# A change to a kernel

A Trainium2 kernel in raw Bass. Each change is traced through the code before it is run; then its result is given, and at the end why.

## The inputs

From the reference program:

~~~python
kernel_name = 'mk_gnn_preln_d1_gnn_r8_ca77dd'
_drawn_inputs = setup_inputs
def setup_inputs(seed: int=0):
    np.random.seed(seed)
    _w = jnp.asarray
    def _rec_inputs():
        import jax
        import jax.numpy as jnp
        _gk = jax.random.key(seed)
        x = -0.000202 + 1 * jax.random.normal(jax.random.fold_in(_gk, 1), (6250, 128), jnp.float32)
        src = jax.random.randint(jax.random.fold_in(_gk, 2), (200000,), 0, 6250, jnp.int32)
        dst = jnp.minimum((6250 * jax.random.uniform(jax.random.fold_in(_gk, 3), (200000,)) ** 2.0).astype(jnp.int32), 49999)
        _o = jnp.argsort(dst, stable=True)
        src = src[_o]
        dst = dst[_o]
        edge_attr_20 = jax.random.uniform(jax.random.fold_in(_gk, 11), (200000, 20), jnp.float32, 0.0, 1)
        edge_weight1 = jax.random.uniform(jax.random.fold_in(_gk, 13), (200000, 1), jnp.float32, 0.0, 1)
        return (x, src, dst, edge_attr_20, edge_weight1)
    x, src, dst, edge_attr_20, edge_weight1 = _rec_inputs()
    def _L0_gnn_setup():
        import jax, jax.numpy as jnp
        import numpy as np
        N_ATOMS = 6250
        N_PAIRS = 200000
        F = 128
        NF = 128
        RBF = 20
        LOG2 = float(np.log(2.0))
        def shifted_softplus(x):
            return jax.nn.softplus(x) - LOG2
        key = jax.random.key(seed)
        ks = jax.random.split(key, 12)
        inv = lambda n: 1.0 / np.sqrt(n)
        return {'atomic_embedding': jax.random.normal(ks[0], (N_ATOMS, F), jnp.float32), 'pair_indices': jax.random.randint(ks[1], (2, N_PAIRS), 0, N_ATOMS, jnp.int32), 'f_ij': jax.random.uniform(ks[2], (N_PAIRS, RBF), jnp.float32), 'f_ij_cutoff': jax.random.uniform(ks[3], (N_PAIRS, 1), jnp.float32), 'W_in': jax.random.normal(ks[4], (F, NF), jnp.float32) * inv(F), 'W_f1': jax.random.normal(ks[5], (RBF, NF), jnp.float32) * inv(RBF), 'b_f1': jnp.zeros((NF,), jnp.float32), 'W_f2': jax.random.normal(ks[6], (NF, NF), jnp.float32) * inv(NF), 'b_f2': jnp.zeros((NF,), jnp.float32), 'W_o1': jax.random.normal(ks[7], (NF, F), jnp.float32) * inv(NF), 'b_o1': jnp.zeros((F,), jnp.float32), 'W_o2': jax.random.normal(ks[8], (F, F), jnp.float32) * inv(F), 'b_o2': jnp.zeros((F,), jnp.float32)}
    _L0_gnn_all = _L0_gnn_setup()
    _L0_gnn_in = {k: v for k, v in _L0_gnn_all.items() if k in ('W_in', 'W_f1', 'b_f1', 'W_f2', 'b_f2', 'W_o1', 'b_o1', 'W_o2', 'b_o2')}
    del _L0_gnn_all
    return {'x': x, 'src': src, 'dst': dst, 'edge_attr_20': edge_attr_20, 'edge_weight1': edge_weight1, 'L0_gnn_W_in': _L0_gnn_in['W_in'], 'L0_gnn_W_f1': _L0_gnn_in['W_f1'], 'L0_gnn_b_f1': _L0_gnn_in['b_f1'], 'L0_gnn_W_f2': _L0_gnn_in['W_f2'], 'L0_gnn_b_f2': _L0_gnn_in['b_f2'], 'L0_gnn_W_o1': _L0_gnn_in['W_o1'], 'L0_gnn_b_o1': _L0_gnn_in['b_o1'], 'L0_gnn_W_o2': _L0_gnn_in['W_o2'], 'L0_gnn_b_o2': _L0_gnn_in['b_o2']}
def setup_inputs(seed=0):
    import zlib
    import numpy as np
    out = dict(_drawn_inputs(seed))
    spreads = {'L0_gnn_b_f1': (0.0, 0.1),
     'L0_gnn_b_f2': (0.0, 0.1),
     'L0_gnn_b_o1': (0.0, 0.1),
     'L0_gnn_b_o2': (0.0, 0.1)}
    factors = {}
    for name, (base, spread) in spreads.items():
        noise = np.random.default_rng([zlib.crc32(name.encode()), seed]).standard_normal(out[name].shape)
        drawn = base * np.exp(spread * noise) if base else spread * noise
        out[name] = jnp.asarray(drawn.astype(out[name].dtype))
    for name, factor in factors.items():
        out[name] = (out[name] * factor).astype(out[name].dtype)
    return out
~~~

## The kernel

This version passes the check below. Parts that the changes do not touch are left out, as marked.

~~~python
from contextlib import ExitStack
import math
import concourse.bass as bass
from concourse import mybir
P = 128
T = 4
# ... lines 7 to 17 stand in the diff
    N, F = x.shape
    E, RBF = edge_attr.shape
    NCH = -(-E // CE)
# ... lines 21 to 23 left out
    G = -(-NCH // P)
    rows_of = [min(P, NCH - g * P) for g in range(G)]
    NB = -(-N // P)
    NLAST = N - (NB - 1) * P
    NQ = -(-NB // 4)
    EB = 3
# ... lines 30 to 33 left out
    NU = NCH // U
    NPE = NU * len(ON_PE)
# ... lines 36 to 42 stand in the diff
    dst_rows = nc.dram_tensor("dst_rows", (NCH, CE), bf16, kind="Internal").ap()
    ctx = ExitStack()
    with ctx:
        def sb(name, shape, dt=fp32):
            return ctx.enter_context(nc.sbuf_tensor(name, shape, dt))
        def sem(name):
            return ctx.enter_context(nc.semaphore(name))
        def high_half(words):
            return words.bitcast(bf16).rearrange("p (n two) -> p n two", two=2)[:, :, 1]
        ident = sb("ident", [P, P])
        ones = sb("ones", [P, P])
        ones_bf = sb("ones_bf", [P, P], bf16)
# ... lines 55 to 61 stand in the diff
        w_in = sb("w_in", [P, F])
        KA = T * RBF
# ... lines 64 to 73 left out
        bf2_mid = sb("bf2_mid", [P, F], bf16)
# ... lines 75 to 81 stand in the diff
        rstd = sb("rstd", [P, NB])
# ... lines 83 to 102 stand in the diff
        dst_rel = region5[:, G * CE // 2:G * CE].bitcast(bf16).rearrange("p (g e) -> p g e", g=G)
        payload = region5[:, 0:2 * T * PC].rearrange("p (h t c) -> p h t c", h=2, t=T)
# ... lines 105 to 108 left out
        region6 = sb("region6", [P, max(ZB * F, 4 * EB * F) + G * 2 * P])
# ... lines 110 to 118 stand in the diff
        spread = sb("spread", [P, G])
        src_col = sb("src_col", [P, G * P, T])
# ... lines 121 to 123 left out
        base_row = sb("base_row", [1, G * P], i32)
# ... lines 125 to 134 stand in the diff
        rank_max = sb("rank_max", [P, 1])
        attr = sb("attr", [P, 4, T * RBF])
        dst_b = sb("dst_b", [P, 4, CE], bf16)
        src_b = sb("src_b", [P, 4, CE], i16)
        xwin = sb("xwin", [P, 4, F])
# ... lines 140 to 152 stand in the diff
        s_chunks = [sem("src_loaded"), sem("dst_loaded"), sem("cutoff_loaded")]
# ... lines 154 to 162 left out
        s_tr = sem("hT_in_psum")
# ... lines 164 to 186 left out
        s_attr = [sem(f"attr_loaded{k}") for k in range(4)]
# ... lines 188 to 192 left out
        s_scat = [sem(f"scattered{t}") for t in range(T)]
        s_aTp = sem("attrT_in_psum")
        s_aT = sem("attrT_ready")
        s_hp = sem("hidden_in_psum")
# ... lines 197 to 199 left out
        s_h = sem("hidden_ready")
# ... lines 201 to 207 stand in the diff
        s_idx = sem("targets_ready")
        s_xgp = sem("xg_in_psum")
        s_xg = sem("xg_ready")
        s_fp = sem("filter_in_psum")
        s_msg = sem("message_ready")
        s_sp = sem("sums_in_psum")
        s_s = sem("sums_ready")
# ... lines 215 to 217 left out
        s_binps = sem("binned_in_psum")
        s_binned = sem("binned_ready")
        s_node = sem("in_node_ready")
        s_dense = sem("node_sums_in_psum")
        s_accT = sem("node_sums_added")
# ... lines 223 to 248 left out
        def known(c):
            return type(c) is int
        def on_pe(u, k):
            return k % U in ON_PE and (not known(u) or 0 <= u * U + k < NU * U)
        def exists(u, k):
            return not known(u) or 0 <= u * U + k < NCH
        def pool_chunk(u, k):
            return exists(u, k) and not on_pe(u, k)
        def pe_until(u, k):
            if known(u):
                return sum(1 for c in range(min(u * U + k + 1, NU * U)) if c % U in ON_PE)
            q, r = divmod(k, U)
            return (u + q) * len(ON_PE) + sum(1 for n in ON_PE if n <= r)
        def pool_until(u, k):
            if known(u):
                return max(0, min(u * U + k + 1, NCH)) - pe_until(u, k)
            q, r = divmod(k, U)
            return (u + q) * (U - len(ON_PE)) + (r + 1 - sum(1 for n in ON_PE if n <= r))
        def wait(eng, semaphore, value):
            if not known(value) or value > 0:
                eng.wait_ge(semaphore, value)
        def after(eng, semaphore, u, k):
            wait(eng, semaphore, u * U + k + 1)
        def after_slot(eng, semaphores, u, k):
            if not known(u) or u * U + k >= 0:
                wait(eng, semaphores[k % 4], (u * (U // 4) + k // 4 + 1) * 16)
        def src_rows_until(u, k):
            if known(u):
                return sum(1 for c in range(k % 4, u * U + k + 1, 4) if c % U not in ON_PE or c >= NU * U)
            q, r = divmod(k, U)
# ... lines 279 to 296 stand in the diff
            for u in range(FIRST_PEELED):
                for k in range(U):
                    step(u, k)
# ... lines 300 to 306 stand in the diff
            for i in range(-2, 6):
                step(i, i % 4)
# ... lines 309 to 315 stand in the diff
        def past(eng, semaphore, c, per=1):
            if not known(c) or c >= 0:
                eng.wait_ge(semaphore, c * per + per)
        def past_slot(eng, semaphores, c, slot, dmas=1):
            if not known(c) or c >= 0:
                eng.wait_ge(semaphores[slot], (c - slot) * (4 * dmas) + 16 * dmas)
# ... lines 322 to 330 left out
        def _(sp):
# ... lines 332 to 388 left out
            def edge_rows(c):
# ... lines 390 to 395 stand in the diff
                    if exists(u, n):
# ... lines 397 to 399 left out
                        sp.dma_start(attr[:, slot, :], edge_rows(c).rearrange("(p t) k -> p (t k)", t=T)).then_inc(s_attr[slot], 16)
                        after(sp, s_oh, u, n - 4)
# ... lines 402 to 408 stand in the diff
                    if exists(u, n):
# ... lines 410 to 412 left out
                        if known(u) and u * U + n == 0:
# ... lines 414 to 419 stand in the diff
                after_parts()
                def step(i, m):
                    c, slot = i + 2, (m + 2) % 4
# ... lines 423 to 429 stand in the diff
                        sp.sem_inc(s_sp_go, 1)
# ... lines 431 to 436 stand in the diff
# ... lines 437 to 445 left out
        def _(pool):
# ... lines 447 to 468 left out
            def scatter(t, slot):
                pool.sem_inc(s_go, 1)
                nc.gpsimd.indirect_dma_start(
                    out=acc[t], out_offset=bass.IndirectOffsetOnAxis(ap=target[:, slot, t:t + 1], axis=0),
                    in_=summed[:, slot, t * F:(t + 1) * F], in_offset=None,
                    compute_op=ALU.add).then_inc(s_scat[t], 16)
            def hybrid_scatters():
                def step(u, k):
                    n = k - 1
                    if pool_chunk(u, n):
                        wait(pool, s_idx, pool_until(u, n))
                        wait(pool, s_s, pool_until(u, n))
                        for t in range(T):
                            wait(pool, s_scat[t], 16 * (pool_until(u, n) - 1))
# ... lines 483 to 522 left out
        def _(act):
# ... lines 524 to 564 left out
            def softplus(z, a, steps, value):
                nc.scalar.activation(a, z, ACT.Abs).then_inc(steps[0], 1)
                act.wait_ge(steps[0], value)
# ... lines 568 to 587 stand in the diff
                        after(act, s_hp, u, n)
# ... lines 589 to 593 left out
                    if exists(u, n):
                        after(act, s_xgp, u, n)
                        after(act, s_msg, u, n - 2)
                        for t in range(T):
# ... lines 598 to 603 stand in the diff
                    if pool_chunk(u, n):
# ... lines 605 to 619 stand in the diff
                        past(act, s_h, c - 2)
                        softplus(hidden_ps, hidden_exp[:, odd, :], (s_size, s_exp, s_log), c + 1)
                    c, slot, odd = i, m, m % 2
                    if there(c):
                        past_slot(act, s_gath, c, slot, T)
                        past(act, s_msg, c - 2)
                        for t in range(T):
# ... lines 627 to 638 stand in the diff
# ... lines 639 to 654 left out
        def _(dve):
            chain = [0]
            def link(ins):
                chain[0] += 1
                ins.then_inc(s_chain, 1)
                dve.wait_ge(s_chain, chain[0])
            V = nc.vector
            V.memset(ones[:, :], 1.0)
            V.memset(attrT[64:96, :, :], 1.0).then_inc(s_ones, 1)
# ... lines 664 to 670 stand in the diff
            link(V.tensor_tensor(row_in_window[:, :], row_in_window[:, :], past_second[:, :], ALU.add))
# ... lines 672 to 674 left out
            V.tensor_scalar(spare_row[:, :], row_no[:, 0:1], float(N), None, ALU.add).then_inc(s_const, 1)
# ... lines 676 to 809 left out
# ... lines 810 to 827 stand in the diff
            def combine(odd):
                V.scalar_tensor_tensor(hidden[:, odd, :], hidden_ps, 0.0, hidden_exp[:, odd, :], ALU.max, ALU.add).then_inc(s_h, 1)
# ... lines 830 to 842 stand in the diff
                        after(dve, s_xgp, u, n - 2)
                        V.tensor_scalar(onehot[0:KW, n % 2, :], dst_b[0:KW, n % 4, :], row_in_window[0:KW, 0:1], None,
                                        ALU.is_equal).then_inc(s_oh, 1)
# ... lines 846 to 851 stand in the diff
                        wait(dve, s_sp, pool_until(u, n - 2))
                        duplicates(u * U + n, n % 4, same[:, n % 2, :])
# ... lines 854 to 878 stand in the diff
                        after(dve, s_msg, u, n)
                        V.tensor_copy(payload[:, h, :, 3 * F:PC], digits[:, bass.ds(kk, 1), :, :].rearrange("p o t d -> p (o t) d"))
                        V.tensor_tensor(middle, whole, top(0), ALU.subtract).then_inc(s_mid, 1)
                        wait(dve, s_mid, kk + 1)
                        V.tensor_tensor(low, middle, top(1), ALU.subtract).then_inc(s_pay, 1)
                    if on_pe(u, k - 2):
# ... lines 885 to 913 stand in the diff
                        past(dve, s_fp, c - 2)
                        combine(odd)
                    c, slot, odd = i, m, m % 2
                    if there(c):
                        past_slot(dve, s_srcb, c, slot)
                        past(dve, s_sp, c - 2)
# ... lines 920 to 936 stand in the diff
            dve.wait_ge(s_res, 1)
            def add_up(q):
                n, h = len(piece(q)) * F, q % 4
                dve.wait_ge(s_ald[h], 16 * T * (q // 4 + 1))
                V.tensor_tensor(acc_sb[:, h, 0, 0:n], acc_sb[:, h, 0, 0:n], acc_sb[:, h, 1, 0:n], ALU.add).then_inc(s_add01, 1)
# ... lines 942 to 979 left out
        def _(pe):
# ... lines 981 to 1047 left out
            for j in range(2 * T):
# ... lines 1049 to 1056 stand in the diff
                ins.then_inc(s_hp, 1)
            def filter_product(odd):
                MM(ps[2], ones_bf[:, :], bf2_parts[:, :, :].rearrange("p t f -> p (t f)"), start=True, stop=False, skip_group_check=True)
                for t in range(T):
                    ins = MM(ps[2][:, t * F:(t + 1) * F], hidden[:, odd, t * P:(t + 1) * P], w_f2[:, :],
                             start=False, stop=(t == T - 1), skip_group_check=True)
# ... lines 1063 to 1108 stand in the diff
                    n = k
                    if exists(u, n):
# ... lines 1111 to 1113 left out
                        for t in range(T):
                            ins = MM(ps[3][:, t * F:(t + 1) * F], onehot[0:KW, n % 2, t * P:(t + 1) * P],
                                     high_half(xwin[0:KW, n % 4, :]), start=True, stop=True)
                        ins.then_inc(s_xgp, 1)
# ... lines 1118 to 1123 stand in the diff
                    if pool_chunk(u, n):
# ... lines 1125 to 1139 stand in the diff
                        past(pe, s_h, c - 1)
                        hidden_product(odd)
                    c, odd = i, m % 2
                    if there(c):
# ... lines 1144 to 1156 stand in the diff
                    n, h = len(piece(q)), q % 2
# ... lines 1158 to 1160 left out
                    for j in range(n):
                        ins = TR(ps[2 + h][:, j * P:(j + 1) * P], total[:, h, j * F:(j + 1) * F], ident[:, :])
                    ins.then_inc(s_tp, 1)
# ... lines 1164 to 1180 left out
def kernel(**inputs):
# ... lines 1182 to 1187 left out
    for name in _INS:
        a = _np.ascontiguousarray(inputs[name])
        arrays[f"in_{name}_dram"] = a
        args.append(nc.dram_tensor(f"in_{name}_dram", a.shape, _mybir.dt.from_np(a.dtype), kind="ExternalInput").ap())
    shape = arrays["in_x_dram"].shape
    args.append(nc.dram_tensor("out_dram", shape, _mybir.dt.float32, kind="ExternalOutput").ap())
# ... lines 1194 to 1196 left out
~~~

## The check

Each version is built for the chip and then run in the instruction-level simulator with its race detector on. The run must end, and the outputs must be finite and agree with the reference within bounds. A version can fail by a data race, a semaphore race, a deadlock, NaN or inf, wrong values, a read of memory that it has not written, or a refusal by the build. The simulator fills memory that was never written with NaN and refuses most reads of bytes that still belong to an earlier tile. The race detector takes semaphore waits and drains, with what follows from them, as order. Queue order serves between TensorE's matmuls and transposes, except in the row-tile case below; on another engine it does not order a compute instruction's write after an earlier compute instruction's read, whatever the distance. It also counts as data races, when nothing orders them, two engines on one PSUM bank and 32-partition quadrant, reads included; two matmuls from different row tiles of one tiling mode into one bank and quadrant; and two Pool instructions in which different Q7 cores both read or both write the same 16 partitions, the cores being counted from each operand's start partition. A wait on an engine's compute instruction covers its earlier compute instructions. Most reads of SBUF or PSUM bytes last written under another tensor's name are refused, padding included.

## Change 1, to the kernel above

~~~diff
--- before.py
+++ after.py
@@ -7,11 +7,13 @@
 CE = P * T
 W = 42
 KW = 3 * W
-U = 8
-ON_PE = (3, 7)
+U = 16
+ON_PE = (3, 7, 11, 15)
 BINS = 16
 CAP = 64
-FIRST_PEELED = 3
+FIRST_PEELED = 2
+SLOTS = 4
+FW = P + 1
 def gnn_kernel(nc, x, src, dst, edge_attr, cutoff, W_in, W_f1, b_f1, W_f2, b_f2, W_o1, b_o1, W_o2, b_o2, out):
     fp32, bf16, fp16, i32, i16 = (mybir.dt.float32, mybir.dt.bfloat16, mybir.dt.float16, mybir.dt.int32, mybir.dt.int16)
     ALU, ACT, AX = mybir.AluOpType, mybir.ActivationFunctionType, mybir.AxisListType
@@ -36,7 +38,8 @@
     NL = NB * P // BINS
     JT = BINS * CAP // P
     PC = 3 * F + 2
-    assert NU >= FIRST_PEELED + 2 and NL <= 512 and NPE % 8 == 0
+    NQU = len(ON_PE)
+    assert NU >= FIRST_PEELED + 2 and NL <= 512 and NPE % 4 == 0 and NQU % SLOTS == 0 and JT == 2 * SLOTS and F == P
     acc = [nc.dram_tensor(f"acc{t}", (ACC_ROWS, F), fp32, kind="Internal").ap() for t in range(T)]
     xw_parts = nc.dram_tensor("xw_parts", (3, N, F), fp32, kind="Internal").ap()
     src_rows = nc.dram_tensor("src_rows", (NCH, CE), i16, kind="Internal").ap()
@@ -55,7 +58,9 @@
         column_no = sb("column_no", [P, P])
         row_no = sb("row_no", [P, 1])
         is_row = sb("is_row", [P, 3])
-        earlier = sb("earlier", [P, P])
+        weight = sb("weight", [P, 1])
+        weight_limit = sb("weight_limit", [P, 1])
+        weight_bits = sb("weight_bits", [P, 1], i32)
         later_bf = sb("later_bf", [P, P], bf16)
         counting = sb("counting", [P, BINS * CAP], fp16)
         spare_row = sb("spare_row", [P, 1])
@@ -75,7 +80,6 @@
         bf2_rest = sb("bf2_rest", [P, F])
         bf2_sum = sb("bf2_sum", [P, F])
         bf2_parts = sb("bf2_parts", [P, T, F], bf16)
-        xs = sb("xs", [P, NB, F])
         stats = sb("stats", [P, NB, 6])
         meanvar = sb("meanvar", [P, NB, 2])
         std = sb("std", [P, NB])
@@ -83,20 +87,25 @@
         region1 = sb("region1", [P, max(3 * G * CE, BINS * NL)])
         chunk_f = region1[:, 0:3 * G * CE].rearrange("p (k g e) -> p k g e", k=3, g=G)
         accT = region1[:, 0:BINS * NL].rearrange("p (b l) -> p b l", b=BINS)
-        region2 = sb("region2", [P, max(NB * F, 4 * T * EB * F, 14 * CE)])
+        pe_src, local_i, bit_i = (region1[:, k * NPE * T:(k + 1) * NPE * T].bitcast(i32).rearrange("p (n t) -> p n t", t=T) for k in range(3))
+        bin_f = region1[:, 3 * NPE * T:4 * NPE * T].rearrange("p (n t) -> p n t", t=T)
+        assert 4 * NPE * T <= G * CE
+        region2 = sb("region2", [P, max(NB * F, 4 * T * EB * F, 14 * CE + 2 * T)])
         normed = region2[:, 0:NB * F].rearrange("p (b f) -> p b f", f=F)
-        hidden_exp, hidden, xg, message, same = (
-            region2[:, k * 2 * CE:(k + 1) * 2 * CE].rearrange("p (h e) -> p h e", h=2) for k in range(5))
-        summed = region2[:, 10 * CE:14 * CE].rearrange("p (s e) -> p s e", s=4)
+        hidden_exp, hidden, xg, same = (
+            region2[:, k * 2 * CE:(k + 1) * 2 * CE].rearrange("p (h e) -> p h e", h=2) for k in range(4))
+        message = region2[:, 14 * CE - 6 * CE:14 * CE - 4 * CE + 2 * T].rearrange("p (h t c) -> p h t c", h=2, t=T)
+        summed = region2[:, 10 * CE + 2 * T:14 * CE + 2 * T].rearrange("p (s e) -> p s e", s=4)
         acc_sb = region2[:, 0:4 * T * EB * F].rearrange("p (h t n) -> p h t n", h=4, t=T)
         region3 = sb("region3", [P, max(2 * G * CE, T * BINS * CAP, T * NPE * BINS // 2)])
         chunk_i = region3[:, 0:2 * G * CE].bitcast(i32).rearrange("p (k g e) -> p k g e", k=2, g=G)
         in_bin = region3[:, 0:T * NPE * BINS // 2].bitcast(bf16).rearrange("p (t n b) -> p t n b", t=T, b=BINS)
         place = region3[:, 0:T * BINS * CAP].bitcast(bf16).rearrange("p (h t n) -> p h t n", h=2, t=T)
         hid_o = region3[:, 0:2 * EB * F].rearrange("p (h n) -> p h n", h=2)
-        region4 = sb("region4", [P, max(2 * 4 * 3 * F, JT * PC, 4 * T * F)])
-        parts = region4[:, 0:2 * 4 * 3 * F].rearrange("p (h k b f) -> p h k b f", h=2, k=3, b=4)
-        binned = region4[:, 0:JT * PC].bitcast(bf16).rearrange("p (h j c) -> p h j c", h=2, j=JT)
+        parts = sb("parts", [P, 2, 3, 4, F])
+        region4 = sb("region4", [P, max(NB * F, SLOTS * JT * PC // 2, 4 * T * F)])
+        xs = region4[:, 0:NB * F].rearrange("p (b f) -> p b f", f=F)
+        binned = region4[:, 0:SLOTS * JT * PC // 2].bitcast(bf16).rearrange("p (h j c) -> p h j c", h=SLOTS, j=JT)
         gathered = region4[:, 0:4 * T * F].rearrange("p (s t f) -> p s t f", s=4, t=T)
         region5 = sb("region5", [P, max(G * CE, 2 * T * PC, 2 * EB * F)])
         src_16 = region5[:, 0:G * CE // 2].bitcast(i16).rearrange("p (g e) -> p g e", g=G)
@@ -110,9 +119,9 @@
         zeros = region6[:, 0:ZB * F]
         diag = region6[:, max(ZB * F, 4 * EB * F):].rearrange("p (g k n) -> p g k n", g=G, k=2)
         total, totalT = (region6[:, k * 2 * EB * F:(k + 1) * 2 * EB * F].rearrange("p (h n) -> p h n", h=2) for k in range(2))
-        region7 = sb("region7", [P, max(2 * 4 * P, 2 * NL, 2 * EB * F)])
+        region7 = sb("region7", [P, max(2 * 4 * P, SLOTS * NL, 2 * EB * F)])
         hT = region7[:, 0:2 * 4 * P].rearrange("p (h n) -> p h n", h=2)
-        in_node = region7[:, 0:2 * NL].bitcast(bf16).rearrange("p (h r l) -> p h r l", h=2, r=2)
+        in_node = region7[:, 0:SLOTS * NL].bitcast(bf16).rearrange("p (q h l) -> p q h l", q=2, h=SLOTS)
         log_o = region7[:, 0:2 * EB * F].rearrange("p (h n) -> p h n", h=2)
         dst_min = sb("dst_min", [P, G])
         dst_max = sb("dst_max", [P, G])
@@ -125,10 +134,6 @@
         widest = sb("widest", [1, 2])
         narrow = sb("narrow", [1, 1])
         in_order = sb("in_order", [1, 1], i32)
-        pe_src = sb("pe_src", [P, NPE, T], i32)
-        local_i = sb("local_i", [P, NPE, T], i32)
-        bit_i = sb("bit_i", [P, NPE, T], i32)
-        bin_f = sb("bin_f", [P, NPE, T])
         digits = sb("digits", [P, NPE, T, 2])
         rank = sb("rank", [P, T, NPE])
         place_col = sb("place_col", [P, NPE, T])
@@ -140,13 +145,12 @@
         dst_now = sb("dst_now", [P, 4, T], i32)
         attrT = sb("attrT", [96, 2, P])
         onehot = sb("onehot", [P, 2, CE], bf16)
-        same_earlier = sb("same_earlier", [P, CE], bf16)
-        n_earlier = sb("n_earlier", [P, 4, T])
         moved = sb("moved", [P, 4, T])
         target = sb("target", [P, 4, T], i32)
         ps_all = ctx.enter_context(nc.psum_tensor("ps", [P, 8, 512], fp32))
         ps = [ps_all[:, i, :] for i in range(8)]
-        attrT_ps, hidden_ps = ps[0], ps[1]
+        attrT_ps, hidden_ps = ps[0], ps[4]
+        sums_ps = ps_all[:, 0:2, P:P + 2 * FW].rearrange("p k (t c) -> p k t c", c=FW)
         binned_ps = ps[5]
         s_xs = [sem(f"x_loaded{k}") for k in range(4)]
         s_w = sem("weights_loaded")
@@ -201,7 +205,8 @@
         s_ones = sem("attrT_ones_ready")
         s_oh = sem("onehot_ready")
         s_same = sem("same_ready")
-        s_first = sem("n_earlier_ready")
+        s_wcol = sem("message_weights_ready")
+        s_last = sem("last_x_reloaded")
         s_go = sem("pool_may_go")
         s_sp_go = sem("sync_may_go")
         s_moved = sem("moved_ready")
@@ -279,18 +284,35 @@
             ours = [n for n in range(k % 4, U, 4) if n not in ON_PE]
             return (u + q) * len(ours) + sum(1 for n in ours if n <= r)
         BINNED_AT = {4: (0,), 5: (1, 2), 6: (3, 4), 7: (5, 6), 8: (7,)}
+        NODES_AT = ((5, 0, (3, 2)), (6, 0, (1, 0)), (7, 1, (3, 2)), (8, 1, (1, 0)))
+        DENSE_AT = ((7, 0), (9, 1))
+        ADDED_AT = ((8, 0), (10, 1))
+        LAST_DENSE = NU * U - U + ON_PE[-1] + DENSE_AT[-1][0]
+        EXTRA = 2 * (SLOTS - 1)
+        def tile_of(kk_slot, i):
+            return (2 * kk_slot + i) % JT
         def binnings(u, k):
             jobs = []
             for off in sorted(BINNED_AT, reverse=True):
                 if (k - off) % U in ON_PE and on_pe(u, k - off):
-                    jobs += [(u, k - off, j) for j in BINNED_AT[off]]
+                    jobs += [(pe_until(u, k - off) - 1, ON_PE.index((k - off) % U) % SLOTS, i) for i in BINNED_AT[off]]
             return jobs
-        def dense_job(u, k):
-            j = (k - 4) % U
-            v = (k - 4 - j) // U - 1
-            if j >= JT or known(u) and not 0 <= u + v < NU:
-                return None
-            return u + v, j
+        def dense_jobs(u, k, table, lag):
+            jobs = []
+            for off, i, *more in sorted(table, reverse=True):
+                if (k - off) % U in ON_PE and on_pe(u, k - off):
+                    jobs.append((pe_until(u, k - off) - 1, ON_PE.index((k - off) % U) % SLOTS, i, *more))
+            if known(u):
+                e = u * U + k - LAST_DENSE - 1 - lag
+                if 0 <= e < EXTRA:
+                    jobs.append((NPE + e // 2, e // 2, e % 2, *[(3, 2, 1, 0) for _ in table[0][2:]]))
+            return jobs
+        def holds(kk, d):
+            return not known(kk) or 0 <= kk - d < NPE
+        def nodes_until(kk, i):
+            if known(kk):
+                return sum(sum(1 for d in range(SLOTS) if holds(q, d)) * (2 if q < kk else i + 1) for q in range(kk + 1))
+            return kk * (2 * SLOTS) + SLOTS * (i + 1) - SLOTS * (SLOTS - 1)
         def hybrid_steps(eng, step):
             for k in (-2, -1):
                 step(0, k)
@@ -300,7 +322,7 @@
             with eng.Fori(0, NU - FIRST_PEELED - 1) as turn:
                 for k in range(U):
                     step(turn + FIRST_PEELED, k)
-            for c in range((NU - 1) * U, max(NCH + 1, NU * U + 4 + JT)):
+            for c in range((NU - 1) * U, max(NCH + 2, LAST_DENSE + EXTRA + 3)):
                 step(c // U, c % U)
         def general_steps(eng, step):
             turns = (NCH - 2 - 6) // 4
@@ -309,7 +331,7 @@
             with eng.Fori(0, turns) as turn:
                 for j in range(4):
                     step(turn * 4 + (6 + j), (6 + j) % 4)
-            for i in range(6 + turns * 4, NCH + 1):
+            for i in range(6 + turns * 4, NCH + 2):
                 step(i, i % 4)
         def there(c):
             return not known(c) or 0 <= c < NCH
@@ -390,6 +412,11 @@
                 if known(c) and c == NCH - 1:
                     return edge_attr[TAIL:E, :]
                 return edge_attr[bass.ds(c * CE, CE), :]
+            def reload_nodes():
+                whole = NB if NLAST == P else NB - 1
+                sp.dma_start(xs[:, 0:whole, :], x[0:whole * P, :].rearrange("(b p) f -> p b f", p=P)).then_inc(s_last, 16)
+                if NLAST < P:
+                    sp.dma_start(xs[0:NLAST, NB - 1, :], x[(NB - 1) * P:N, :]).then_inc(s_last, 16)
             def hybrid_loads():
                 def step(u, k):
                     n, slot = k + 2, (k + 2) % 4
@@ -402,7 +429,7 @@
                         sp.sem_inc(s_sp_go, 1)
                         sp.dma_start(dst_b[:, slot, :], dst_rows[bass.ds(c, 1), :].to_broadcast([P, CE])).then_inc(s_dstb[slot], 16)
                     if pool_chunk(u, n):
-                        wait(sp, s_first, pool_until(u, n - 4))
+                        wait(sp, s_same, pool_until(u, n - 4))
                         sp.sem_inc(s_sp_go, 1)
                         sp.dma_start(src_b[:, slot, :], src_rows[bass.ds(u * U + n, 1), :].to_broadcast([P, CE])).then_inc(s_srcb[slot], 16)
                     n, slot = k + 1, (k + 1) % 4
@@ -414,6 +441,8 @@
                             after_parts()
                         sp.dma_start(xwin[0:KW, slot, :], xw_parts[:, bass.ds(base, W), :]).then_inc(s_xwin[slot], 16)
                 hybrid_steps(sp, step)
+                sp.wait_ge(s_dense, 2 * NPE + EXTRA)
+                reload_nodes()
                 for t in range(T):
                     sp.wait_ge(s_scat[t], 16 * pool_until(NU, NCH))
             def general_loads():
@@ -423,7 +452,7 @@
                     if there(c):
                         past(sp, s_aTp, c - 4)
                         sp.dma_start(attr[:, slot, :], edge_rows(c).rearrange("(p t) k -> p (t k)", t=T)).then_inc(s_attr[slot], 16)
-                        past(sp, s_first, c - 4)
+                        past(sp, s_same, c - 4)
                         sp.sem_inc(s_sp_go, 1)
                         sp.dma_start(src_b[:, slot, :], src_rows[bass.ds(c, 1), :].to_broadcast([P, CE])).then_inc(s_srcb[slot], 16)
                         past_slot(sp, s_gath, c - 4, slot, T)
@@ -431,6 +460,8 @@
                         ends = dst[TAIL:E] if known(c) and c == NCH - 1 else dst[bass.ds(c * CE, CE)]
                         sp.dma_start(dst_now[:, slot, :], ends.rearrange("(p t) -> p t", t=T)).then_inc(s_dnow[slot], 16)
                 general_steps(sp, step)
+                sp.wait_ge(s_xg, NCH)
+                reload_nodes()
                 for t in range(T):
                     sp.wait_ge(s_scat[t], 16 * NCH)
             sp.wait_ge(s_base, 1)
@@ -568,20 +599,15 @@
                 nc.scalar.activation(a, a, ACT.Exp, scale=-1.0).then_inc(steps[1], 1)
                 act.wait_ge(steps[1], value)
                 nc.scalar.activation(a, a, ACT.Ln, bias=1.0).then_inc(steps[2], 1)
-            def take_binned(u, n, j):
-                kk = pe_until(u, n) - 1
-                h = ON_PE.index(n % U)
-                q = n // U
-                wait(act, s_binps, kk * JT + j + 1)
-                wait(act, s_dense, (u + q - 1) * JT + j + 1)
+            def take_binned(kk, h, i):
+                j = tile_of(h, i)
+                wait(act, s_binps, kk * JT + i + 1)
+                before = (h - 1 - j // 2) % SLOTS + 1
+                if holds(kk, SLOTS):
+                    wait(act, s_dense, (kk - before) * 2 + j % 2 + 1)
                 nc.scalar.activation(binned[:, h, j, :], binned_ps[:, 0:PC], ACT.Copy).then_inc(s_binned, 1)
             def hybrid_evacuations():
                 def step(u, k):
-                    n = k + 2
-                    if exists(u, n):
-                        after(act, s_aTp, u, n)
-                        after(act, s_hp, u, n - 2)
-                        nc.scalar.activation(attrT[0:KA, n % 2, :], attrT_ps[0:KA, n % 2 * P:n % 2 * P + P], ACT.Copy).then_inc(s_aT, 1)
                     jobs = binnings(u, k)
                     n = k + 1
                     if exists(u, n):
@@ -598,6 +624,11 @@
                             last = nc.scalar.activation(xg[:, n % 2, t * F:(t + 1) * F], ps[3][:, t * F:(t + 1) * F], ACT.Copy,
                                                         scale=cut_col[:, bass.ds(u * U + n, 1), t])
                         last.then_inc(s_xg, 1)
+                    n = k + 2
+                    if exists(u, n):
+                        after(act, s_aTp, u, n)
+                        after(act, s_hp, u, n - 2)
+                        nc.scalar.activation(attrT[0:KA, n % 2, :], attrT_ps[0:KA, 0:P], ACT.Copy).then_inc(s_aT, 1)
                     for job in jobs[1:]:
                         take_binned(*job)
                     n = k - 1
@@ -605,15 +636,10 @@
                         wait(act, s_sp, pool_until(u, n))
                         for t in range(T):
                             wait(act, s_scat[t], 16 * pool_until(u, n - 4))
-                        nc.scalar.activation(summed[:, n % 4, :], ps[4][:, :], ACT.Copy).then_inc(s_s, 1)
+                        nc.scalar.activation(summed[:, n % 4, :].rearrange("p (k t f) -> p k t f", k=2, t=2), sums_ps[:, :, :, 0:F], ACT.Copy).then_inc(s_s, 1)
                 hybrid_steps(act, step)
             def general_evacuations():
                 def step(i, m):
-                    c = i + 2
-                    if there(c):
-                        past(act, s_aTp, c)
-                        past(act, s_hp, c - 2)
-                        nc.scalar.activation(attrT[0:KA, m % 2, :], attrT_ps[0:KA, m % 2 * P:m % 2 * P + P], ACT.Copy).then_inc(s_aT, 1)
                     c, odd = i + 1, (m + 1) % 2
                     if there(c):
                         past(act, s_hp, c)
@@ -627,12 +653,17 @@
                             last = nc.scalar.activation(xg[:, odd, t * F:(t + 1) * F], gathered[:, slot, t, :], ACT.Copy,
                                                         scale=cut_col[:, bass.ds(c, 1), t])
                         last.then_inc(s_xg, 1)
+                    c = i + 2
+                    if there(c):
+                        past(act, s_aTp, c)
+                        past(act, s_hp, c - 2)
+                        nc.scalar.activation(attrT[0:KA, m % 2, :], attrT_ps[0:KA, 0:P], ACT.Copy).then_inc(s_aT, 1)
                     c, slot = i - 1, (m - 1) % 4
                     if there(c):
                         past(act, s_sp, c)
                         for t in range(T):
                             past(act, s_scat[t], c - 4, 16)
-                        nc.scalar.activation(summed[:, slot, :], ps[4][:, :], ACT.Copy).then_inc(s_s, 1)
+                        nc.scalar.activation(summed[:, slot, :].rearrange("p (k t f) -> p k t f", k=2, t=2), sums_ps[:, :, :, 0:F], ACT.Copy).then_inc(s_s, 1)
                 general_steps(act, step)
             act.wait_ge(s_ones, 1)
             if REPEATED:
@@ -664,7 +695,9 @@
             V.memset(ones_bf[:, :], 1.0)
             dve.wait_ge(s_iota, 3)
             V.tensor_scalar(ident[:, :], column_no[:, :], row_no[:, 0:1], None, ALU.is_equal)
-            V.tensor_scalar(earlier[:, :], column_no[:, :], row_no[:, 0:1], None, ALU.is_lt)
+            link(V.tensor_scalar(weight_bits[:, :], row_no[:, 0:1], -1.0, 127.0 + 63.0, ALU.mult, ALU.add))
+            link(V.tensor_scalar(weight[:, :].bitcast(i32), weight_bits[:, :], 23, None, ALU.logical_shift_left))
+            V.tensor_scalar(weight_limit[:, :], weight[:, :], 2.5, None, ALU.mult)
             V.tensor_scalar(later_bf[:, :], column_no[:, :], row_no[:, 0:1], None, ALU.is_gt)
             V.tensor_scalar(row_in_window[:, :], row_no[:, 0:1], float(W), -float(W), ALU.is_ge, ALU.mult)
             link(V.tensor_scalar(past_second[:, :], row_no[:, 0:1], float(2 * W), -float(W), ALU.is_ge, ALU.mult))
@@ -810,18 +843,17 @@
             dve.wait_ge(s_col, 2 * G)
             if REPEATED:
                 V.memset(cut_col[0:REPEATED // T, NCH - 1, :], 0.0).then_inc(s_cut, 1)
+            dve.wait_ge(s_tr, NQ)
+            V.tensor_copy(message[:, :, :, F:FW].rearrange("p h t o -> p (h t) o"),
+                          weight[:, 0:1].unsqueeze(1).to_broadcast([P, 2 * T, 1])).then_inc(s_wcol, 1)
             def duplicates(c, slot, same_half):
                 V.tensor_tensor(same_half.rearrange("p (t e) -> p t e", t=T),
                                 src_b[:, slot, :].rearrange("p (t e) -> p t e", t=T),
                                 src_col[:, bass.ds(c, 1), :].rearrange("p o t -> p (o t)").unsqueeze(2).to_broadcast([P, T, P]),
                                 ALU.is_equal).then_inc(s_same, 1)
-                for t in range(T):
-                    last = V.scalar_tensor_tensor(same_earlier[:, t * P:(t + 1) * P], src_b[:, slot, t * P:(t + 1) * P],
-                                                  src_col[:, bass.ds(c, 1), t], earlier[:, :],
-                                                  ALU.is_equal, ALU.mult, accum_out=n_earlier[:, slot, t:t + 1])
-                last.then_inc(s_first, 1)
             def move(slot):
-                V.tensor_scalar(moved[:, slot, :], n_earlier[:, slot, :], 0.0, spare_row[:, 0:1], ALU.is_gt, ALU.mult).then_inc(s_moved, 1)
+                V.tensor_scalar(moved[:, slot, :].rearrange("p (k t) -> p k t", k=2), sums_ps[:, :, :, F], weight_limit[:, 0:1],
+                                spare_row[:, 0:1], ALU.is_gt, ALU.mult).then_inc(s_moved, 1)
             def aim(c, slot):
                 V.tensor_tensor(target[:, slot, :], moved[:, slot, :], src_col[:, bass.ds(c, 1), :].rearrange("p o t -> p (o t)"),
                                 ALU.max).then_inc(s_idx, 1)
@@ -830,13 +862,21 @@
             def hybrid_work():
                 def places(u, n, tiles):
                     kk = pe_until(u, n) - 1
-                    h = ON_PE.index(n % U)
+                    h = ON_PE.index(n % U) % 2
                     if tiles[0] == 0:
                         wait(dve, s_binps, (kk - 1) * JT)
                     for t in tiles:
                         V.tensor_scalar(place[:, h, t, :], counting[:, :], place_col[:, bass.ds(kk, 1), t], None,
                                         ALU.is_equal).then_inc(s_place, 1)
                 def step(u, k):
+                    n = k - 2
+                    if pool_chunk(u, n):
+                        wait(dve, s_sp, pool_until(u, n))
+                        move(n % 4)
+                        wait(dve, s_moved, pool_until(u, n))
+                        for t in range(T):
+                            wait(dve, s_scat[t], 16 * pool_until(u, n - 4))
+                        aim(u * U + n, n % 4)
                     n = k + 1
                     if exists(u, n):
                         after_slot(dve, s_dstb, u, n)
@@ -846,6 +886,15 @@
                         after(dve, s_log, u, n)
                         after(dve, s_fp, u, n - 1 - 1)
                         combine(n % 2)
+                    for kk, h, i in dense_jobs(u, k, ADDED_AT, 1):
+                        j = tile_of(h, i)
+                        wait(dve, s_dense, kk * 2 + i + 1)
+                        into = accT[:, 2 * j:2 * j + 2, :]
+                        if known(kk) and kk < SLOTS:
+                            V.tensor_copy(into, ps_all[:, 6:8, 0:NL]).then_inc(s_accT, 1)
+                        else:
+                            wait(dve, s_accT, (kk - SLOTS) * 2 + i + 1)
+                            V.tensor_tensor(into, into, ps_all[:, 6:8, 0:NL], ALU.add).then_inc(s_accT, 1)
                     n = k
                     if pool_chunk(u, n):
                         wait(dve, s_srcb[n % 4], 16 * src_rows_until(u, n))
@@ -854,25 +903,19 @@
                     if exists(u, n):
                         after(dve, s_fp, u, n)
                         after(dve, s_xg, u, n)
+                        filtered = ps[2].rearrange("p (t f) -> p t f", t=T)
+                        gate = xg[:, n % 2, :].rearrange("p (t f) -> p t f", t=T)
                         if on_pe(u, n):
                             kk = pe_until(u, n) - 1
                             wait(dve, s_binps, (kk - 1) * JT)
-                            V.tensor_tensor(payload[:, ON_PE.index(n % U), :, 0:F], ps[2].rearrange("p (t f) -> p t f", t=T),
-                                            xg[:, n % 2, :].rearrange("p (t f) -> p t f", t=T), ALU.mult).then_inc(s_msg, 1)
+                            V.tensor_tensor(payload[:, ON_PE.index(n % U) % 2, :, 0:F], filtered, gate, ALU.mult).then_inc(s_msg, 1)
                             places(u, n, (0, 1))
                         else:
-                            V.tensor_tensor(message[:, n % 2, :], ps[2], xg[:, n % 2, :], ALU.mult).then_inc(s_msg, 1)
-                    if pool_chunk(u, n):
-                        wait(dve, s_first, pool_until(u, n))
-                        move(n % 4)
-                        wait(dve, s_moved, pool_until(u, n))
-                        for t in range(T):
-                            wait(dve, s_scat[t], 16 * pool_until(u, n - 4))
-                        aim(u * U + n, n % 4)
+                            V.tensor_tensor(message[:, n % 2, :, 0:F], filtered, gate, ALU.mult).then_inc(s_msg, 1)
                     n = k - 1
                     if on_pe(u, n):
                         kk = pe_until(u, n) - 1
-                        h = ON_PE.index(n % U)
+                        h = ON_PE.index(n % U) % 2
                         whole, middle, low = (payload[:, h, :, i * F:(i + 1) * F] for i in range(3))
                         def top(i):
                             return payload_high[:, h, :, i * F:(i + 1) * F]
@@ -885,29 +928,29 @@
                         places(u, k - 2, (2,))
                     if on_pe(u, k - 3):
                         places(u, k - 3, (3,))
-                    job = dense_job(u, k)
-                    if job:
-                        v, j = job
-                        wait(dve, s_dense, v * JT + j + 1)
-                        into = accT[:, 2 * j:2 * j + 2, :]
-                        if known(v) and v == 0:
-                            V.tensor_copy(into, ps_all[:, 6:8, 0:NL]).then_inc(s_accT, 1)
-                        else:
-                            V.tensor_tensor(into, into, ps_all[:, 6:8, 0:NL], ALU.add).then_inc(s_accT, 1)
-                    job = dense_job(u, k + 1)
-                    if job:
-                        v, j = job
-                        wait(dve, s_dense, v * JT + j - 1)
-                        for r in range(len(ON_PE)):
-                            wait(dve, s_binned, (v * len(ON_PE) + r) * JT + j + 1)
-                            V.tensor_scalar(in_node[:, j % 2, r, :], counting[:, 0:NL], binned[:, r, j, 3 * F:3 * F + 1],
-                                            binned[:, r, j, 3 * F + 1:PC], ALU.subtract, ALU.is_equal).then_inc(s_node, 1)
+                    for kk, h, i, ages in dense_jobs(u, k, NODES_AT, 0):
+                        j = tile_of(h, i)
+                        wait(dve, s_dense, kk * 2 + i - 1)
+                        for d in ages:
+                            if holds(kk, d):
+                                slot = (h - d) % SLOTS
+                                wait(dve, s_binned, (kk - d) * JT + i + 2 * d + 1)
+                                V.tensor_scalar(in_node[:, i, slot, :], counting[:, 0:NL], binned[:, slot, j, 3 * F:3 * F + 1],
+                                                binned[:, slot, j, 3 * F + 1:PC], ALU.subtract, ALU.is_equal).then_inc(s_node, 1)
                 hybrid_steps(dve, step)
-                dve.wait_ge(s_accT, NU * JT)
+                dve.wait_ge(s_accT, 2 * NPE + EXTRA)
             def general_work():
                 V.memset(accT, 0.0).then_inc(s_accz_T, 1)
                 dve.wait_ge(s_accz_T, 1)
                 def step(i, m):
+                    c, slot = i - 2, (m - 2) % 4
+                    if there(c):
+                        past(dve, s_sp, c)
+                        move(slot)
+                        past(dve, s_moved, c)
+                        for t in range(T):
+                            past(dve, s_scat[t], c - 4, 16)
+                        aim(c, slot)
                     c, odd = i + 1, (m + 1) % 2
                     if there(c):
                         past(dve, s_log, c)
@@ -920,17 +963,13 @@
                         duplicates(c, slot, same[:, odd, :])
                         past(dve, s_fp, c)
                         past(dve, s_xg, c)
-                        V.tensor_tensor(message[:, odd, :], ps[2], xg[:, odd, :], ALU.mult).then_inc(s_msg, 1)
-                        past(dve, s_first, c)
-                        move(slot)
-                        past(dve, s_moved, c)
-                        for t in range(T):
-                            past(dve, s_scat[t], c - 4, 16)
-                        aim(c, slot)
+                        V.tensor_tensor(message[:, odd, :, 0:F], ps[2].rearrange("p (t f) -> p t f", t=T),
+                                        xg[:, odd, :].rearrange("p (t f) -> p t f", t=T), ALU.mult).then_inc(s_msg, 1)
                 general_steps(dve, step)
             payload_high = payload.rearrange("p h t c -> p (h t c)").bitcast(bf16).rearrange(
                 "p (h t c two) -> p h t c two", h=2, t=T, two=2)[:, :, :, :, 1]
             both(dve, lambda: dve.value_load(in_order[0:1, 0:1], min_val=0, max_val=1), hybrid_work, general_work)
+            dve.wait_ge(s_last, 32 if NLAST < P else 16)
             V.tensor_tensor(xs[:, 0:NB - 1, :], xs[:, 0:NB - 1, :],
                             bo2_row[:, :].unsqueeze(1).to_broadcast([P, NB - 1, F]), ALU.add)
             V.tensor_tensor(xs[0:NLAST, NB - 1, :], xs[0:NLAST, NB - 1, :], bo2_row[0:NLAST, :], ALU.add).then_inc(s_res, 1)
@@ -1049,8 +1088,8 @@
                 ranks(j)
             pe.wait_ge(s_rmax, 1)
             TR(ps[7][0:1, 0:P], rank_max[:, 0:1], ident[:, :]).then_inc(s_rmps, 1)
-            def transposed_attr(slot, odd):
-                TR(attrT_ps[0:KA, odd * P:odd * P + P], attr[:, slot, :], ident[:, :]).then_inc(s_aTp, 1)
+            def transposed_attr(slot):
+                TR(attrT_ps[0:KA, 0:P], attr[:, slot, :], ident[:, :]).then_inc(s_aTp, 1)
             def hidden_product(odd):
                 for t in range(T):
                     ins = MM(hidden_ps[:, t * P:(t + 1) * P], w_f1[:, t, :], attrT[0:KA + 1, odd, :], start=True, stop=True)
@@ -1063,46 +1102,40 @@
                 ins.then_inc(s_fp, 1)
             def same_product(odd):
                 for t in range(T):
-                    ins = MM(ps[4][:, t * F:(t + 1) * F], same[:, odd, t * P:(t + 1) * P], message[:, odd, t * F:(t + 1) * F],
-                             start=True, stop=True)
+                    ins = MM(sums_ps[:, t // 2, t % 2, :], same[:, odd, t * P:(t + 1) * P], message[:, odd, t, :], start=True, stop=True)
                 ins.then_inc(s_sp, 1)
             payload_high = payload.rearrange("p h t c -> p (h t c)").bitcast(bf16).rearrange(
                 "p (h t c two) -> p h t c two", h=2, t=T, two=2)[:, :, :, :, 1]
-            def bin_up(u, n, j):
-                kk = pe_until(u, n) - 1
-                h = ON_PE.index(n % U)
-                if j == 0:
+            def bin_up(kk, h, i):
+                j = tile_of(h, i)
+                if i == 0:
                     wait(pe, s_pay, kk + 1)
                     wait(pe, s_place, T * (kk + 1))
-                wait(pe, s_binned, kk * JT + j)
+                wait(pe, s_binned, kk * JT + i)
                 for t in range(T):
-                    ins = MM(binned_ps[:, 0:PC], place[:, h, t, j * P:(j + 1) * P], payload_high[:, h, t, :],
+                    ins = MM(binned_ps[:, 0:PC], place[:, h % 2, t, j * P:(j + 1) * P], payload_high[:, h % 2, t, :],
                              start=(t == 0), stop=(t == T - 1))
                 ins.then_inc(s_binps, 1)
+            def add_nodes(kk, h, i):
+                j = tile_of(h, i)
+                wait(pe, s_node, nodes_until(kk, i))
+                wait(pe, s_accT, kk * 2 + i)
+                ages = [d for d in (3, 2, 1, 0) if holds(kk, d)]
+                for d in ages:
+                    slot = (h - d) % SLOTS
+                    for part in range(3):
+                        for r in range(2):
+                            rows = slice(r * CAP, (r + 1) * CAP)
+                            ins = MM(ps[6 + r][:, 0:NL], binned[rows, slot, j, part * F:(part + 1) * F], in_node[rows, i, slot, :],
+                                     start=(d == ages[0] and part == 0), stop=(d == ages[-1] and part == 2))
+                ins.then_inc(s_dense, 1)
             def hybrid_products():
                 def step(u, k):
-                    n = k + 2
-                    if exists(u, n):
-                        after_slot(pe, s_attr, u, n)
-                        after(pe, s_aT, u, n - 1)
-                        transposed_attr(n % 4, n % 2)
                     n = k + 1
                     if exists(u, n):
                         after(pe, s_aT, u, n)
                         after(pe, s_h, u, n - 1)
                         hidden_product(n % 2)
-                    job = dense_job(u, k)
-                    if job:
-                        v, j = job
-                        wait(pe, s_node, (v * JT + j + 1) * len(ON_PE))
-                        wait(pe, s_accT, v * JT + j)
-                        for h in range(len(ON_PE)):
-                            for i in range(3):
-                                for r in range(2):
-                                    rows = slice(r * CAP, (r + 1) * CAP)
-                                    ins = MM(ps[6 + r][:, 0:NL], binned[rows, h, j, i * F:(i + 1) * F], in_node[rows, j % 2, h, :],
-                                             start=(h == 0 and i == 0), stop=(h == len(ON_PE) - 1 and i == 2))
-                        ins.then_inc(s_dense, 1)
                     jobs = binnings(u, k)
                     for job in jobs[:1]:
                         bin_up(*job)
@@ -1118,6 +1151,15 @@
                         after(pe, s_h, u, n)
                         after(pe, s_msg, u, n - 1)
                         filter_product(n % 2)
+                    n = k + 2
+                    if exists(u, n):
+                        after_slot(pe, s_attr, u, n)
+                        after(pe, s_aT, u, n - 1)
+                        wait(pe, s_s, pool_until(u, n - 4))
+                        wait(pe, s_moved, pool_until(u, n - 4))
+                        transposed_attr(n % 4)
+                    for job in dense_jobs(u, k, DENSE_AT, 0):
+                        add_nodes(*job)
                     for job in jobs[1:]:
                         bin_up(*job)
                     n = k - 1
@@ -1125,15 +1167,13 @@
                         wait(pe, s_same, pool_until(u, n))
                         after(pe, s_msg, u, n)
                         wait(pe, s_s, pool_until(u, n) - 1)
+                        wait(pe, s_moved, pool_until(u, n) - 1)
+                        if exists(u, n + 3):
+                            after(pe, s_aT, u, n + 3)
                         same_product(n % 2)
                 hybrid_steps(pe, step)
             def general_products():
                 def step(i, m):
-                    c, slot, odd = i + 2, (m + 2) % 4, m % 2
-                    if there(c):
-                        past_slot(pe, s_attr, c, slot)
-                        past(pe, s_aT, c - 1)
-                        transposed_attr(slot, odd)
                     c, odd = i + 1, (m + 1) % 2
                     if there(c):
                         past(pe, s_aT, c)
@@ -1144,13 +1184,24 @@
                         past(pe, s_h, c)
                         past(pe, s_msg, c - 1)
                         filter_product(odd)
+                    c, slot = i + 2, (m + 2) % 4
+                    if there(c):
+                        past_slot(pe, s_attr, c, slot)
+                        past(pe, s_aT, c - 1)
+                        past(pe, s_s, c - 4)
+                        past(pe, s_moved, c - 4)
+                        transposed_attr(slot)
                     c, odd = i - 1, (m - 1) % 2
                     if there(c):
                         past(pe, s_same, c)
                         past(pe, s_msg, c)
                         past(pe, s_s, c - 1)
+                        past(pe, s_moved, c - 1)
+                        if there(c + 3):
+                            past(pe, s_aT, c + 3)
                         same_product(odd)
                 general_steps(pe, step)
+            pe.wait_ge(s_wcol, 1)
             both(pe, lambda: pe.value_load(in_order[0:1, 0:1], min_val=0, max_val=1), hybrid_products, general_products)
             for q in range(NPC + 2):
                 if q < NPC:
~~~

### Trace

1. The diff in its order.
- Constants: U 8→16, ON_PE four slots, FIRST_PEELED 2, SLOTS 4, FW 129.
- Asserts: NPE, JT and F conditions.
- SBUF: `earlier` goes; `weight`, `weight_limit`, `weight_bits` come.
- `xs` moves into region4; pe_src, local_i, bit_i, bin_f move into region1; `message` and `summed` shift in region2; `parts` gets its own tensor; region7 grows.
- PSUM: `hidden_ps` goes to bank 4; `sums_ps` takes banks 0 and 1, columns 128 to 385; `attrT_ps` keeps bank 0, columns 0 to 127.
- Semaphores: `s_first` goes; `s_wcol` and `s_last` come.
- Schedules: NODES_AT, DENSE_AT, ADDED_AT, EXTRA; loop tails to at least NCH + 2.
- SP: waits on `s_same` for src_b, and reloads xs.
- ACT: `take_binned` over four slots; attrT copy later in the step; summed reads `sums_ps`.
- DVE: weights, the message weight column, `move` reading PSUM at n = k-2, new accT and in_node jobs.
- PE: transposes later, `same_product` with 129 columns, `add_nodes`.

2. Sizes. N=6250 gives NB=49, NLAST=106, NL=392. E=200000 gives NCH=391, G=4. U=16 gives NU=24, NPE=96, JT=8, PC=386. The asserts hold: 24 ≥ 4, 96%4=0, 4%4=0, 8=2·4, F=128, and 4·96·4=1536 ≤ 2048. In region2, message runs from 4096 to 5128, which is 1032 = 2·4·129 elements, and summed runs from 5128 to 7176, the region's size. `binned` needs 4·8·386/2 = 6176 floats, and region4 holds 6272. Region4 plus parts total 9344 floats, where xs plus the old region4 took 6272+3088=9360. Region7 grows by about 2 KiB while four [P,96,4] tensors, 6 KiB, disappear. Space closes.

3. Does the weight test match the old count of earlier duplicates? `weight_bits` is 190-p, shifted by 23 gives 2^(63-p). Column F of the product is the sum over matching rows q of 2^(63-q). With no earlier match the sum is below 2w; with one it is at least 3w. The limit 2.5w separates them. Rounding in fp32 cannot cross that gap. The two `link` calls order the bits, the shift and the limit. Values agree.

4. Is the message column written before PE reads it? The DVE copy fills columns F:FW of both halves and increments `s_wcol`; `pe.wait_ge(s_wcol, 1)` precedes the branch. Later products write only `0:F`. That closes it, under the same tensor name region2.

5. Bank 0, PE against ACT on the attribute transpose. In step k PE does `transposed_attr` for n=k+2 after waiting for `s_s` and `s_moved` of n-4 = k-2, so the sums of chunk k-2 are read by both ACT and DVE before PE writes bank 0. The following `same_product` for k-1 waits `after(pe, s_aT, u, n + 3)`, which is k+2, so ACT has left attrT by then. It also waits for `s_s` and `s_moved` up to its predecessor. PE writes against both readers are ordered.

6. Bank 0 and 1, ACT against DVE. Both engines read the same sums:
- ACT, n=k-1: `wait(act, s_sp, pool_until(u, n))`, four waits on s_scat for n-4, then an ACT Copy of `sums_ps[:, :, :, 0:F]`, incrementing s_s.
- DVE, n=k-2: `wait(dve, s_sp, pool_until(u, n))`, then `move`, a tensor_scalar on `sums_ps[:, :, :, F]`, incrementing s_moved.

Does anything order these two for one chunk? Chunk 0 by hand: PE runs same_product(0) in its step 1 and sets s_sp=1. ACT in step 1 ends with its summed(0) read, waiting for s_sp 1; its s_scat values are 16·pool_until(-4)=0, so no wait. DVE's step 2 begins with move(0), waiting for s_sp 1 as well. So both follow the same increment.

7. Could DVE have learnt of s_s indirectly? In step 1 DVE waits on s_log(2), s_fp(1), s_xg(1). ACT issues softplus(2) and xg(1) before summed(0), so those increments do not cover it. PE's s_fp(1) and s_sp(0) come before or with the event that releases ACT. PE waits on s_s(0) only in later work, same_product(1) and transposed_attr(4), whose signals come after move(0) in DVE's stream. The printed DVE step holds no wait on s_s.

In the other direction ACT's branch waits on s_sp and s_scat of n-4 only. The scatter of a chunk does follow its s_idx, hence its s_moved, but for chunk 0 no scatter precedes the read, and in steady state those waits concern chunk n-4. ACT never waits on s_moved of chunk n in these lines. The pair is unordered for every pool chunk.

8. Does it matter that the columns are disjoint and both are reads? The Trainium skill's PSUM page says ScalarE-read with VectorE-read on one bank and quadrant raises `PSUM_COLLISION`, even at disjoint columns, and the check counts reads. Both accesses span 128 partitions in banks 0 and 1. This is a finding. In the old code `move` read `n_earlier` in SBUF, so the PSUM read is new.

9. Other bank-0 pairs of ACT and DVE: ACT's attrT read for k+2 follows transposed_attr(k+2), which waited on s_moved(k-2); the later move(k-1) follows same_product(k-1), which waited on s_aT(k+2). Those two close. Bank 4: ACT's softplus read of hidden_ps comes before DVE's `combine` through s_log.

10. Dense bookkeeping. For ring slot h and tile i, j=(2h+i)%8; for age d the tile's index inside that older chunk is i+2d, the number in `(kk - d) * JT + i + 2 * d + 1`. `nodes_until` at 3 ≤ kk < NPE gives 8kk-12+4(i+1), matching the warm-up of 1, 2, 3 holders twice. DVE's in_node at offsets 5 to 8 precede PE's dense at 7 and 9, and binned i=0 is made at 4. EXTRA=6 drains NPE to NPE+2, so the total is 2·96+6=198, as awaited. No deadlock appears.

11. `take_binned` overwriting a slot: slot h, kk=4, h=0, i=0: before=(0-1-0)%4+1=4, so s_dense ≥ 1, the dense of kk 0, i 0, tile 0, which was the last use of that tile from chunk 0 at age 0. Chunk 0's tile 0 belongs to age 0 only, as j=2h at h=0. That closes.

12. Reload: SP waits for s_dense 198, so PE and DVE are done with binned; DVE waits for s_last 32, the sum of two DMAs with the full count. Rows of xs beyond 106 in block 48 are not read by the printed adds. Whether region1's integer overlays meet a live chunk_f lies in lines left out.

13. Forecast: the build should go through and values and counts look right, but ACT's summed copy and DVE's `move` read banks 0 and 1 after the same s_sp with nothing between them. It is met from chunk 0 on every schedule, so a data race on a PSUM bank is expected first.

Verdict before the run: it fails with a data race (chance of passing: 9 in 100).

### Result

The version failed with a data race.

~~~text
PsumBankConflict: PSUM bank conflict (core 0): Activation READ(ps) and the earlier DVE READ(ps) both use PSUM bank 0, partitions 0-31, and nothing orders them: the earlier instruction is DVE instruction #292 and engine Activation is only synchronized with DVE instructions through #287.
Prior Instruction I-7988 : DVE TensorScalarPtr wait:S[sums_in_psum]>=1 out=[dt.float32@moved_set:[[16, 128], [1, 4]]] in=[dt.float32@ps_set+256:[[4096, 128], [512, 2], [129, 2]], dt.float32@weight_limit_set:[[1, 128], [1, 1]], dt.float32@spare_row_set:[[1, 128], [1, 1]]] op0=AluOpType.is_gt reverse0=False op1=AluOpType.mult reverse1=False apply_transpose=False is_tensor_scalar_addr=False is_scalar_tensor_tensor=False is_tensor_tensor_scan=False negate_second_output=False  update:S[moved_ready]++1
Current Instruction I-4592 : ACT Activation wait:S[sums_in_psum]>=1 out=[dt.float32@region2_set+5128:[[7176, 128], [1, 512]]] in=[dt.float32@ps_set+128:[[4096, 128], [512, 2], [129, 2], [1, 128]], 0, 1, 0] func=ActivationFunctionType.Copy  update:S[sums_ready]++1
~~~

## Trying a fix

Steps 6 to 8 of the trace found this. DVE I-7988 reads `ps_set+256`, Activation I-4592 reads `ps_set+128`; both wait `S[sums_in_psum]>=1` and share bank 0. Activation is synchronized only through DVE #287, not #292. Having `move` wait for `s_s` in both branches orders every pair.

~~~diff
--- before.py
+++ after.py
@@ -872,5 +872,5 @@
                     n = k - 2
                     if pool_chunk(u, n):
-                        wait(dve, s_sp, pool_until(u, n))
+                        wait(dve, s_s, pool_until(u, n))
                         move(n % 4)
                         wait(dve, s_moved, pool_until(u, n))
@@ -946,5 +946,5 @@
                     c, slot = i - 2, (m - 2) % 4
                     if there(c):
-                        past(dve, s_sp, c)
+                        past(dve, s_s, c)
                         move(slot)
                         past(dve, s_moved, c)
~~~

`s_s` counts ACT's copies, each issued after its `s_sp` wait, so it orders the matmul and ACT's read before `move`. A cycle does not appear: ACT's copy needs PE's same step and scatters four chunks back, while DVE already waited for `s_xg` of the newer chunk. Counts and space stay unchanged. The remaining risk is a fault hidden behind this one, likely in the overlays of region1 and region4 or a bank reused from setup. Chance of passing: 69 in 100.

The patched version passed the check.

The run confirms that with `move` waiting for `s_s` in both branches no conflict or deadlock remains in the check; it was not run on a chip. The general branch's edit was not tested alone. This is a cure: ACT's read of `sums_ps` now ends before DVE's begins. It gives up the overlap of these two reads for one chunk and keeps the whole change. The forecast's hidden fault in region1, region4 or a setup bank, a guess at left-out lines, did not show.

## Why change 1 failed

The deciding rule is in the check: two engines on one PSUM bank and 32-partition quadrant conflict when nothing orders them, reads included, whatever the columns. Before the change `move` read `n_earlier`, written by `accum_out` in SBUF, and of the two engines only ACT read the sums. A chip can go wrong too: the Trainium skill's PSUM page reports that overlapping ScalarE and VectorE reads of one bank and quadrant raise `PSUM_COLLISION` and mostly return wrong data.

The trace in hindsight. Steps 6 to 8 decided it, and they hold. The size and count recounts hold as well: 5128 to 7176 in region2, 9344 against 9360 floats, and 2·96+6 = 198. The doubt in step 12 about the region1 overlay rested on left-out lines; the patched version keeps that overlay and passes the check. The trace named no second fault, and none showed.

To carry over. When a change makes a second engine read a PSUM bank and quadrant that another engine also reads, check that semaphore waits, direct or through other engines, order the two readers. A shared wait on the producing matmul does not order them, and unordered accesses to disjoint columns of one bank and quadrant still conflict.
